# A change to a kernel

A Trainium2 kernel in raw Bass. Each change is traced through the code before it is run; then its result is given, and at the end why.

## The inputs

From the reference program:

~~~python
kernel_name = 'mk_adj_ffn_d2_adj_r2_7ddf5a'
~~~

The reference program's inputs, by name, type and shape:

~~~text
x: float32 [3327, 256]
adj: float32 [3327, 3327]
L0_gnn_weight: float32 [256, 256]
L0_gnn_bias: float32 [256]
L0_gnn_node_w: float32 [256, 1]
L0_gnn_edge_w: float32 [256, 256]
L0_ffn_Wg: float32 [256, 8]
L0_ffn_bg: float32 [8]
L0_ffn_W1: float32 [8, 256, 512]
L0_ffn_W3: float32 [8, 256, 512]
L0_ffn_W2: float32 [8, 512, 256]
L1_gnn_W: float32 [256, 256]
L1_gnn_b: float32 [256]
L1_ffn_gate_w: float32 [8, 256]
L1_ffn_w1: float32 [8, 1024, 256]
L1_ffn_b1: float32 [8, 1024]
L1_ffn_w2: float32 [8, 256, 1024]
L1_ffn_b2: float32 [8, 256]
~~~

## The kernel

This version passes the check below. Parts that the changes do not touch are left out, as marked.

~~~python
import concourse.bass as bass
from concourse import mybir
from contextlib import ExitStack
F32 = mybir.dt.float32
F32R = mybir.dt.float32r
F16 = mybir.dt.float16
BF16 = mybir.dt.bfloat16
I32 = mybir.dt.int32
ALU = mybir.AluOpType
ACT = mybir.ActivationFunctionType
AX = mybir.AxisListType.X
RMAX = bass.bass_isa.ReduceOp.max
RADD = bass.bass_isa.ReduceOp.add
P = 128
N = 3327
T = (N + P - 1) // P
# ... lines 17 to 19 left out
D = 256
KD = D // P
EPS = 1e-5
BIG = 2.0 ** 100
CH = 512
CHUNKS = [(c, min(CH, NP - c)) for c in range(0, NP, CH)]
NC = len(CHUNKS)
GROUPS = [(g, min(4, T - g)) for g in range(0, T, 4)]
NG = len(GROUPS)
GROUP = 2
NT = T // GROUP
assert NT * GROUP == T and GROUP * D == CH
E = 8
H0 = 512
H1 = 1024
# ... lines 35 to 45 stand in the diff
        step(t, t // 2, t % 2, False, t == count - 1)
def each(eng, lo, hi, step):
    turns = (hi - lo) // 3
    if turns > 1:
        with eng.Fori(0, turns) as i:
            for j in range(3):
                step(i * 3 + (lo + j))
    else:
        turns = 0
    for t in range(lo + 3 * turns, hi):
        step(t)
def known(t):
    return isinstance(t, int)
class Chain:
    def __init__(self, eng, sem):
        self.eng, self.sem, self.n = eng, sem, 0
# ... lines 62 to 66 left out
    def __init__(self, nc, ctx, name):
        self.nc, self.ctx, self.name, self.sems = nc, ctx, name, []
        ctx.callback(self.end)
    def sb(self, name, shape, dt=F32):
        return self.ctx.enter_context(self.nc.sbuf_tensor(f"{self.name}_{name}", shape, dt))
    def sem(self, name):
        self.sems.append(self.nc.alloc_semaphore(f"{self.name}_{name}"))
        return self.sems[-1]
    def end(self):
        self.nc.clear_and_free_semaphores(self.sems)
        self.nc.all_engine_barrier()
# ... lines 78 to 82 left out
    base = (T - 1) * P
# ... lines 84 to 88 left out
    for lo, hi, (sem, n) in ((0, mid, arrived[0]), (mid, T - 1, arrived[1]), (T - 1, T, arrived[2])):
        dve.wait_ge(sem, n)
        each(dve, lo, hi, lambda t: dve.bn_stats(ST[:, t, :], X[:, t, :]).then_inc(link.sem, 1))
    link.n = start + T
    dve.wait_ge(link.sem, link.n)
def row_statistics(dve, link, ST, MV, var_ready, std_ready):
    me, qe, mo, qo = (ST[:, :, k] for k in (1, 2, 4, 5))
    mean, rstd, var, tmp = (MV[:, k, :] for k in range(4))
# ... lines 97 to 104 left out
    link(dve.reciprocal(rstd, tmp))
    link(dve.tensor_tensor(tmp, rstd, rstd, ALU.mult))
    link(dve.tensor_tensor(tmp, tmp, var, ALU.mult))
    link(dve.tensor_scalar(tmp, tmp, -0.5, 1.5, ALU.mult, ALU.add))
    link(dve.tensor_tensor(rstd, rstd, tmp, ALU.mult))
# ... lines 110 to 115 stand in the diff
        X = s.sb("x", [P, T, D])
        MV = s.sb("mean_var", [P, 4, T])
        XS = s.sb("normed", [P, 2, D])
        XT = s.sb("normed_t", [P, 2, KD, P])
        EW = s.sb("edge_w", [P, KD, D])
        WN = s.sb("weight_node", [P, KD, D + 1])
        ID = s.sb("identity", [P, P])
# ... lines 123 to 125 left out
        HT, SUP, NATT = a["HT"], a["SUP"], a["NATT"]
# ... lines 127 to 132 left out
        consts = s.sem("constants_ready")
        var_ready, std_ready = s.sem("variance_ready"), s.sem("std_ready")
        normed, transposed, xt_ready = s.sem("normed"), s.sem("transposed"), s.sem("xt_ready")
# ... lines 136 to 138 left out
        with nc.Block() as block:
# ... lines 140 to 167 left out
                def norm(t, slot, first):
                    if not first:
                        dve.wait_ge(transposed, t - 1)
                    dve.tensor_scalar(XS[:, slot, :], X[:, t, :], MV[:, 0, bass.ds(t, 1)], MV[:, 1, bass.ds(t, 1)],
                                      ALU.subtract, ALU.mult).then_inc(normed, 1)
                def step(t, uses, slot, first, last):
                    if not known(t) or t + 2 < T:
                        norm(t + 2, slot, False)
                    dve.wait_ge(hi_ready, t * 2 + 1)
                    dve.tensor_copy(NL[:, bass.ds(t, 1)], bank[2 + slot][:, D:D + 1])
                    dve.tensor_tensor(SUP[:, t, 1, :], bank[2 + slot][:, 0:D], SUP[:, t, 0, :].bitcast(F32), ALU.subtract).then_inc(lo_ready, 1)
                    dve.wait_ge(hi_ready, t * 2 + 2)
                    dve.tensor_tensor(HT[:, 1, :, bass.ds(t * P, P)],
                                      bank[4 + slot][:, 0:D].rearrange("p (k n) -> p k n", k=KD),
                                      HT[:, 0, :, bass.ds(t * P, P)].bitcast(F32), ALU.subtract).then_inc(lo_ready, 1)
# ... lines 183 to 202 left out
                def copy_t(t, slot, first):
                    act.wait_ge(transposed, t + 1)
                    if not first:
                        act.wait_ge(projected, t - 1)
                    act.copy(XT[:, slot, :, :], bank[slot][:, 0:D].rearrange("p (k n) -> p k n", k=KD)).then_inc(xt_ready, 1)
                def step(t, uses, slot, first, last):
                    if not last:
                        copy_t(t + 1, 1 - slot, first and slot == 0)
                    act.wait_ge(projected, t + 1)
                    act.copy(SUP[:, t, 0, :], bank[2 + slot][:, 0:D]).then_inc(hi_ready, 1)
                    act.copy(HT[:, 0, :, bass.ds(t * P, P)],
                             bank[4 + slot][:, 0:D].rearrange("p (k n) -> p k n", k=KD)).then_inc(hi_ready, 1)
# ... lines 215 to 219 left out
            def _(pe):
                def flip(t, slot, first):
                    pe.wait_ge(normed, t + 1)
                    if not first:
                        pe.wait_ge(xt_ready, t - 1)
                    for k in range(KD):
                        last = pe.transpose(bank[slot][:, k * P:(k + 1) * P], XS[:, slot, k * P:(k + 1) * P], ID[:])
                    last.then_inc(transposed, 1)
                def step(t, uses, slot, first, last):
# ... lines 229 to 237 left out
                    for f in range(KD):
                        for k in range(KD):
                            ins = pe.matmul(bank[4 + slot][:, f * P:(f + 1) * P], EW[:, k, f * P:(f + 1) * P],
                                            XT[:, slot, k, :], start=k == 0, stop=k == KD - 1)
                    ins.then_inc(projected, 1)
                pe.wait_ge(consts, 2)
                flip(0, 0, True)
# ... lines 245 to 251 stand in the diff
        ADJ = a["ADJ"]
        NEG = s.sb("mask", [P, 2, NP], BF16)
        SC = s.sb("scores", [P, 2, NP])
        HS = s.sb("h_tile", [P, 2, 2, KD, P], F32R)
        PT = s.sb("probs_t", [P, 2, 2, CH], F32R)
        ID = s.sb("identity", [P, P])
        XB = s.sb("x", [P, 2, D])
        XO = s.sb("x_out", [P, 2, D])
        BB = s.sb("bias", [P, D])
        MX = s.sb("max", [P, 2, NC])
        TAKER = s.sb("wait_taker", [P, 2, NC])
        SM = s.sb("small", [P, 2, 6])
        consts = s.sem("constants_ready")
# ... lines 265 to 267 left out
        x_in = [s.sem(f"x_loaded{i}") for i in range(2)]
# ... lines 269 to 272 left out
        max_ready, out_part, out_ready = s.sem("max_ready"), s.sem("out_part"), s.sem("out_ready")
        flipped, hi_ready, lo_ready = s.sem("probs_transposed"), s.sem("probs_hi"), s.sem("probs_lo")
# ... lines 275 to 281 stand in the diff
        def half(slot, g):
            return (slot + g) % 2
        with nc.Block() as block:
            @block.sync
            def _(sp):
                sp.wait_ge(edge, 1)
                sp.dma_start(BB[:], a["bias"].partition_broadcast(P)).then_inc(bias_in, 16)
                def store(t, slot):
                    sp.wait_ge(out_ready, t + 1)
                    sp.dma_start(rows(a["x1"], t), XO[:, slot, :]).then_inc(x_out[slot], 16)
                def step(t, uses, slot, first, last):
                    if not first:
                        sp.wait_ge(mask_ready, t - 1)
                    base = (T - 1) * P
                    tail = ((0, TAIL_A), (TAIL_A, TAIL))
                    if last:
                        for lo, hi in tail:
                            sp.dma_start(ADJ[lo:hi, slot, 0:N], a["adj"][base + lo:base + hi, :]).then_inc(adj_in[slot], 16)
                    elif not first:
# ... lines 301 to 314 stand in the diff
            def _(pool):
                pool.memset(ID[:], 0.0).then_inc(consts, 1)
                pool.wait_ge(consts, 1)
                pool.affine_select(out=ID[:], in_=ID[:], compare_op=ALU.not_equal, fill=1.0, base=0,
                                   pattern=[[-1, P]], channel_multiplier=1).then_inc(consts, 1)
                pool.memset(ADJ[:, :, N:NP], 0.0).then_inc(edge, 1)
                def step(t, uses, slot, first, last):
                    if not first:
                        pool.wait_ge(adj_in[slot], uses * 16 + (16 if last else 0))
                        pool.wait_ge(masked, (t - 1) * NC)
                        pool.wait_ge(mask_out[slot], uses * 16)
# ... lines 326 to 335 stand in the diff
                    act.wait_ge(neg_max, t + 1)
                    act.activation(SC[:, slot, :], SC[:, slot, :], ACT.Exp, bias=SM[:, slot, 0:1],
                                   accum_out=SM[:, slot, 1:2]).then_inc(exp_done, 1)
                    for g, (g0, gn) in enumerate(GROUPS):
                        act.wait_ge(flipped, t * NG + g + 1)
# ... lines 341 to 347 left out
            def _(dve):
                def rest(t, slot, groups):
                    for g in groups:
                        g0, gn = GROUPS[g]
                        dve.wait_ge(hi_ready, t * NG + g + 1)
                        dve.tensor_tensor(PT[:, half(slot, g), 1, 0:gn * P], bank[4 + half(slot, g)][:, 0:gn * P],
                                          PT[:, half(slot, g), 0, 0:gn * P].bitcast(F32), ALU.subtract).then_inc(lo_ready, 1)
                def score(t, slot, first, midway=None):
# ... lines 356 to 371 left out
                    dve.tensor_scalar(SM[:, slot, 0:1], SM[:, slot, 2:3], -1.0, None, ALU.mult).then_inc(neg_max, 1)
                def step(t, uses, slot, first, last):
                    if last:
# ... lines 375 to 381 stand in the diff
                    dve.scalar_tensor_tensor(SM[:, slot, 5:6], SM[:, slot, 4:5], SM[:, slot, 3:4],
                                             NATT[:, bass.ds(t, 1)], ALU.mult, ALU.mult).then_inc(factor, 1)
# ... lines 384 to 390 stand in the diff
                    dve.wait_ge(x_ready, t + 1)
                    dve.scalar_tensor_tensor(XO[:, slot, :], bank[6 + slot][:, D:2 * D], SM[:, slot, 5:6],
                                             XO[:, slot, :], ALU.mult, ALU.add).then_inc(out_part, 1)
                    dve.wait_ge(out_part, t + 1)
# ... lines 395 to 404 stand in the diff
                    pe.wait_ge(h_ready, t + 1)
                    for c, (c0, cn) in enumerate(CHUNKS):
# ... lines 407 to 413 left out
                        for n, (hs, hm) in enumerate(parts):
                            for k in range(KD):
                                ins = pe.matmul(bank[c % 4][:, 0:cn], HS[:, slot, hs, k, :], HT[:, hm, k, c0:c0 + cn],
                                                start=n == 0 and k == 0, stop=n == 2 and k == KD - 1)
                        ins.then_inc(qk_done, 1)
                def flip(t, slot, g, first):
                    g0, gn = GROUPS[g]
                    if not (first and slot == 0 and g < 2):
                        pe.wait_ge(lo_ready, t * NG + g - 1)
                    for j in range(gn):
                        ins = pe.transpose(bank[4 + half(slot, g)][:, j * P:(j + 1) * P],
                                           SC[:, slot, (g0 + j) * P:(g0 + j + 1) * P], ID[:])
                    ins.then_inc(flipped, 1)
# ... lines 427 to 456 left out
def combine(nc, a, bank, x_in, gates, x_out, parts):
    with ExitStack() as ctx:
        s = Stage(nc, ctx, "comb1" if parts is not None else "comb2")
        X = s.sb("x", [P, T, D])
        Y = s.sb("y", [P, 2, T, D])
        edges = [0, 3, 9, 15, 21, 24, T]
        spans = list(zip(edges[:-1], edges[1:]))
        y_loaded = [[s.sem(f"y{k}_loaded{i}") for i in range(len(spans))] for k in range(2)]
        x_loaded = [s.sem(f"x_loaded{i}") for i in range(len(spans))]
        gated = [s.sem(f"y{k}_gated") for k in range(2)]
# ... lines 467 to 469 left out
        var_ready, std_ready = s.sem("variance_ready"), s.sem("std_ready")
        normed, hi_ready = s.sem("normed"), s.sem("hi_ready")
        if parts is not None:
            MV = s.sb("mean_var", [P, 4, T])
        def by_tile(dram):
            return dram.rearrange("(t p) d -> p t d", p=P)
        with nc.Block() as block:
# ... lines 477 to 513 left out
                def rest(n):
                    lo, hi = spans[n]
                    dve.wait_ge(hi_ready, n + 1)
                    dve.tensor_tensor(parts[:, lo:hi, 1, :], Y[:, 0, lo:hi, :], parts[:, lo:hi, 0, :], ALU.subtract)
# ... lines 518 to 525 left out
            def _(act):
                for n, (lo, hi) in enumerate(spans):
                    for k in range(2):
                        act.wait_ge(y_loaded[k][n], 16)
                        each(act, lo, hi, lambda t: act.mul(Y[:, k, t, :], Y[:, k, t, :], gates[:, k, bass.ds(t, 1)]).then_inc(gated[k], 1))
                if parts is None:
                    return
                square_root(act, MV, var_ready, std_ready)
# ... lines 534 to 554 stand in the diff
        SCAN = [s.sb(f"scan{i}", [P, E, T]) for i in range(3)]
        EX = [s.sb(f"per_expert{i}", [P, E]) for i in range(4)]
        SL, SI, QI = s.sb("slot", [P, 2, T]), s.sb("slot_int", [P, 2, T], I32), s.sb("place_int", [P, 2, T], I32)
        SF, QF = s.sb("slot_tile", [P, 2, T], BF16), s.sb("slot_place", [P, 2, T], BF16)
        OQ, OS = s.sb("hot_place", [P, 2, 2, GROUP, P], BF16), s.sb("hot_tile", [P, 2, 2, GROUP, S], BF16)
# ... lines 560 to 604 stand in the diff
                                   pattern=[[-P, T]], channel_multiplier=-1).then_inc(consts, 1)
                small = dict(allow_small_or_imprecise_dtypes=True)
                pool.iota(IE[:], [[1, E]], base=0, channel_multiplier=0, **small).then_inc(consts, 1)
                pool.iota(IK[:], [[P, T]], base=0, channel_multiplier=0, **small).then_inc(consts, 1)
                pool.iota(IQ[:], [[1, P]], base=0, channel_multiplier=0, **small).then_inc(consts, 1)
                pool.iota(IS[:], [[1, S]], base=0, channel_multiplier=0, **small).then_inc(consts, 1)
                pool.iota(ROW[:], [[P, S]], base=PAIR_ROWS + 1, channel_multiplier=1, **small).then_inc(consts, 1)
                pool.iota(TILE[:], [[T, 2], [1, T]], base=0, channel_multiplier=0, **small).then_inc(consts, 1)
# ... lines 613 to 638 stand in the diff
                pe.matmul(bank[7][:, 0:T * E], ONES[:], used, start=True, stop=True).then_inc(counted, 1)
                def invert(t, uses, slot, first, last):
                    pe.wait_ge(hot_ready, t + 1)
                    for n in range(2 * GROUP):
                        k, j = divmod(n, GROUP)
                        ins = pe.matmul(bank[0][:, 0:2 * S], OQ[:, slot, k, j, :], OV[:, slot, k, j, :, :].rearrange("p v s -> p (v s)"),
                                        start=first and slot == 0 and n == 0, stop=last and n == 2 * GROUP - 1)
                    ins.then_inc(hot_used, 1)
# ... lines 647 to 680 stand in the diff
                    return v.unsqueeze(1).to_broadcast([P, T, E])
                A, B, C = (w[:] for w in W3D)
                m = [TOP[:, 0, :], TOP[:, 1, :]]
                rest = LG[:]
# ... lines 685 to 699 left out
                link(dve.tensor_tensor(r["gates"][:, 1, :], r["gates"][:, 0, :], TOP[:, 3, :], ALU.mult))
# ... lines 701 to 767 left out
                link(dve.tensor_scalar(v1, v0, NP + 0.5, -float(NP), ALU.is_gt, ALU.mult))
                link(dve.scalar_tensor_tensor(v2, v0, -1.0, v1, ALU.add, ALU.add))
                link(dve.tensor_scalar(v1, v2, 0.0, None, ALU.max))
                link(dve.tensor_copy(r["tok"][:], v1))
class Weights:
# ... lines 773 to 786 stand in the diff
            sp.dma_start(self.BO[:], self.b_out.partition_broadcast(P)).then_inc(self.b_loaded, 16)
def experts(nc, a, bank, name, w, H, r):
    gated = w.b_in is None
    KH = H // P
    HB = H // CH
    WIN = 2 * H if gated else H
    assert WIN == 2 * CH
    WI, WO = w.WI, w.WO
    with ExitStack() as ctx:
        s = Stage(nc, ctx, name)
        ID = s.sb("identity", [P, P])
        XG = s.sb("x_gathered", [P, 2, D])
        TAKER = s.sb("wait_taker", [P, 2, 2])
        ZERO = s.sb("zero", [NP - N, D])
        XT = s.sb("x_t", [P, 2, 2, KD, P], F32R)
# ... lines 802 to 805 left out
        DVE_TAKER = s.sb("dve_wait_taker", [P, 1])
# ... lines 807 to 809 left out
        consts = s.sem("identity_ready")
# ... lines 811 to 813 left out
        x_flipped, xt_hi, xt_ready = s.sem("x_transposed"), s.sem("xt_hi"), s.sem("xt_ready")
# ... lines 815 to 829 left out
        with nc.Block() as block:
# ... lines 831 to 861 left out
                def step(t, uses, slot, first, last):
                    if nxt := ahead(t, uses, slot, 2):
                        gather(*nxt)
                    if before := ahead(t, uses, slot, -1):
                        scatter(*before)
                    if last:
                        scatter(t, uses, slot)
# ... lines 869 to 917 left out
                def step(t, uses, slot, first, last):
                    flip_hidden(t, uses, slot)
                    if nxt := ahead(t, uses, slot, 1):
                        first_layer(*nxt)
                    if nxt := ahead(t, uses, slot, 2):
                        flip_x(*nxt)
                    second_layer(t, uses, slot)
# ... lines 925 to 958 left out
                def step(t, uses, slot, first, last):
                    hidden_out(t, uses, slot)
                    nxt = ahead(t, uses, slot, 1)
                    if gated and nxt:
                        silu(*nxt)
                    if nxt := ahead(t, uses, slot, 2):
                        copy_x(*nxt)
# ... lines 966 to 973 left out
            def _(dve):
# ... lines 975 to 1053 left out
                if not gated:
                    dve.wait_ge(w.b_loaded, 32)
                hidden(0, 0, 0)
                load_expert(1, 0)
# ... lines 1058 to 1064 stand in the diff
    with ExitStack() as ctx:
        s = Stage(nc, ctx, "nbr")
        NEG = s.sb("mask", [P, 2, NP], BF16)
        ID, IDF = s.sb("identity", [P, P], BF16), s.sb("identity_f32", [P, P])
        AT = s.sb("adj_t", [P, 2, 8 * P], F16)
        WT = s.sb("w_t", [P, KD, D])
        BB = s.sb("bias", [P, D])
        XB, XO = s.sb("x", [P, 2, D]), s.sb("x_out", [P, 2, D])
        AGH, AG = s.sb("sum_hi", [P, 2, D]), s.sb("sum", [P, 2, D])
        AGT = s.sb("sum_t", [P, 2, KD, P])
        PRE = s.sb("before_relu", [P, 2, D])
        consts, w_loaded = s.sem("identity_ready"), s.sem("w_loaded")
        mask_in = [s.sem(f"mask_loaded{i}") for i in range(2)]
        x_loaded = [s.sem(f"x_loaded{i}") for i in range(2)]
        x_stored = [s.sem(f"x_stored{i}") for i in range(2)]
        flipped, at_ready, used = s.sem("mask_transposed"), s.sem("adj_t_ready"), s.sem("group_multiplied")
# ... lines 1081 to 1087 stand in the diff
            def _(sp):
                def store(t, slot):
                    sp.wait_ge(x_ready, t + 1)
                    sp.dma_start(a["x3"][bass.ds(t * P, P), :], XO[:, slot, :]).then_inc(x_stored[slot], 16)
                def step(t, uses, slot, first, last):
# ... lines 1093 to 1104 stand in the diff
            def _(pool):
                for n, i in enumerate((ID, IDF)):
                    pool.memset(i[:], 0.0).then_inc(consts, 1)
# ... lines 1108 to 1113 stand in the diff
                    g0, gn = GS[g]
                    if g == 0:
                        pe.wait_ge(mask_in[slot], (uses + 1) * 16)
                    if not (first and slot == 0 and g < 2):
                        pe.wait_ge(at_ready if g % 2 == 0 else at_odd, t * (G // 2) + g // 2)
                    for j in range(gn):
                        ins = pe.transpose(bf[g % 2][:, j * P:(j + 1) * P], NEG[:, slot, (g0 + j) * P:(g0 + j + 1) * P], ID[:])
                    ins.then_inc(flipped, 1)
# ... lines 1122 to 1158 left out
                flip(0, 0, 0, 0, True)
                pe.wait_ge(w_loaded, 32)
                tiles(pe, T, step)
            @block.scalar
# ... lines 1163 to 1168 stand in the diff
                        act.wait_ge(used, t * G + g - 1)
                    w = GS[g][1] * P
# ... lines 1171 to 1193 left out
            def _(dve):
# ... lines 1195 to 1200 left out
                def add(t, slot, first):
# ... lines 1202 to 1204 left out
                    dve.tensor_tensor(AG[:, slot, :], bank[2 + slot][:, D:2 * D], AGH[:, slot, :], ALU.add).then_inc(ag_ready, 1)
                def finish(t, uses, slot, first):
                    dve.wait_ge(out_done, t + 1)
                    dve.tensor_tensor(PRE[:, slot, :], bank[6 + slot][:, 0:D], BB[:], ALU.add).then_inc(pre_ready, 1)
# ... lines 1209 to 1231 stand in the diff
        def dram(name, shape, dt=F32):
            return nc.dram_tensor(name, shape, dt, kind="Internal").ap()
        def routing(name, keep):
            t = lambda what, shape, dt: keep.enter_context(nc.sbuf_tensor(f"{name}_{what}", shape, dt))
            return dict(gates=t("gates", [P, 2, T], F32), tok=t("tok", [P, S], I32), dst=t("dst", [P, S], I32),
                        expert=t("expert", [P, S], I32))
        a = dict(x=x, adj=adj, weight=weight, bias=bias, node_w=node_w, edge_w=edge_w, w_t=w_t, b=b)
        a["mask"] = dram("mask", [T, P, NP], BF16)
        for name in ("x1", "x2", "x3", "xn"):
# ... lines 1241 to 1269 stand in the diff
        e, n, m = w.shape
        return np.ascontiguousarray(w.reshape(e, n // P, P, m).transpose(2, 1, 0, 3).reshape(P, n // P, e * m))
    w13 = np.concatenate([i["L0_ffn_W1"], i["L0_ffn_W3"]], axis=2)
    return dict(
        x=i["x"], adj=i["adj"], weight=i["L0_gnn_weight"], bias=i["L0_gnn_bias"], node_w=i["L0_gnn_node_w"],
        edge_w=i["L0_gnn_edge_w"], wg=blocks(i["L0_ffn_Wg"][None]), bg=i["L0_ffn_bg"], w13=blocks(w13),
        w2=blocks(i["L0_ffn_W2"]), w_t=blocks(i["L1_gnn_W"].T[None]), b=i["L1_gnn_b"],
        gate_t=blocks(i["L1_ffn_gate_w"].T[None]), w1_t=blocks(i["L1_ffn_w1"].transpose(0, 2, 1)),
        b1=i["L1_ffn_b1"].reshape(E * H1 // P, P).T, w2_t=blocks(i["L1_ffn_w2"].transpose(0, 2, 1)), b2=i["L1_ffn_b2"].reshape(-1))
# ... lines 1279 to 1284 left out
    for name, value in layout({k: np.asarray(v) for k, v in inputs.items()}).items():
        value = np.ascontiguousarray(value)
# ... lines 1287 to 1292 left out
~~~

## The check

Each version is built for the chip and then run in the instruction-level simulator with its race detector on. The run must end, and the outputs must be finite and agree with the reference within bounds. A version can fail by a data race, a semaphore race, a deadlock, NaN or inf, wrong values, a read of memory that it has not written, or a refusal by the build. The simulator fills memory that was never written with NaN and refuses most reads of bytes that still belong to an earlier tile.

## Change 1, to the kernel above

~~~diff
--- before.py
+++ after.py
@@ -35,11 +35,11 @@
 PAIRS = 2 * N
 S = (PAIRS - E) // P + E
 PAIR_ROWS = 2 * NP
-def tiles(eng, count, step):
+def tiles(eng, count, step, head=2):
     turns = (count - 2) // 2
-    step(0, 0, 0, True, False)
-    step(1, 0, 1, True, False)
-    with eng.Fori(1, turns) as i:
+    for t in range(head):
+        step(t, t // 2, t % 2, t < 2, False)
+    with eng.Fori(head // 2, turns) as i:
         step(i * 2, i, 0, False, False)
         step(i * 2 + 1, i, 1, False, False)
     for t in range(2 * turns, count):
@@ -110,6 +110,91 @@
 def square_root(act, MV, var_ready, std_ready):
     act.wait_ge(var_ready, 1)
     act.activation(MV[:, 3, :], MV[:, 2, :], ACT.Sqrt).then_inc(std_ready, 1)
+class Gate:
+    NORM_STEPS = 8
+    PIECES = 4
+    def __init__(self, s, XO, gate_w, gate_b, LG, xn):
+        self.XO, self.gate_w, self.gate_b, self.LG, self.xn = XO, gate_w, gate_b, LG, xn
+        self.GW, self.GB = s.sb("gate_w", [P, E, D]), s.sb("gate_b", [P, E])
+        self.PR = s.sb("gate_products", [P, E, D])
+        self.XN = s.sb("x_normed", [P, 2, D])
+        self.ROW, self.MV = s.sb("row_sums", [P, 2, 6]), s.sb("mean_var", [P, 2, 2])
+        self.RS, self.C = s.sb("rstd", [P, 2, 4]), s.sb("constants", [P, 4])
+        self.TAKER, self.POOL_TAKER = s.sb("wait_taker", [P, 1]), s.sb("pool_wait_taker", [P, 1])
+        self.LS = s.sb("logit_sums", [P, 2, E])
+        self.w_loaded, self.w_ready = s.sem("gate_w_loaded"), s.sem("gate_w_ready")
+        self.sums_ready, self.stats_ready = s.sem("row_sums_ready"), s.sem("row_stats_ready")
+        self.norm_step, self.normed = s.sem("norm_step"), s.sem("normed")
+        self.product_ready, self.reduced = s.sem("products_ready"), s.sem("products_reduced")
+        self.logits_ready = s.sem("logits_ready")
+        self.xn_stored = [s.sem(f"normed_stored{i}") for i in range(2)]
+    def load(self, act):
+        flat = self.gate_w.rearrange("p k e -> (p k e)")
+        act.dma_start(self.PR[:].rearrange("p e d -> p (e d)"), flat.partition_broadcast(P)).then_inc(self.w_loaded, 16)
+        if self.gate_b is not None:
+            act.dma_start(self.GB[:], self.gate_b.partition_broadcast(P)).then_inc(self.w_loaded, 16)
+    def prepare(self, pool):
+        for k, value in enumerate((EPS, -1.0, -0.5, 1.5)):
+            pool.memset(self.C[:, k:k + 1], value).then_inc(self.w_ready, 1)
+        if self.gate_b is None:
+            pool.memset(self.GB[:], 0.0).then_inc(self.w_ready, 1)
+        pool.wait_ge(self.w_loaded, 16 if self.gate_b is None else 32)
+        raw = self.PR[:].rearrange("p e d -> p (e d)").rearrange("p (q k e) -> p e k q", k=KD, e=E)
+        for k in range(KD):
+            pool.tensor_copy(self.GW[:, :, k * P:(k + 1) * P], raw[:, :, k, :]).then_inc(self.w_ready, 1)
+        pool.wait_ge(self.w_ready, self.n_ready())
+    def n_ready(self):
+        return KD + 4 + (self.gate_b is None)
+    def stats(self, dve, t, slot):
+        dve.bn_stats(self.ROW[:, slot, :], self.XO[:, slot, :]).then_inc(self.sums_ready, 1)
+        dve.wait_ge(self.sums_ready, t + 1)
+        if not known(t) or t >= 2:
+            dve.wait_ge(self.normed, t - 1)
+        dve.memset(self.TAKER[:], 0.0)
+        dve.bn_aggr(self.MV[:, slot, :], self.ROW[:, slot, :]).then_inc(self.stats_ready, 1)
+    def norm(self, pool, t, uses, slot):
+        def link(ins):
+            ins.then_inc(self.norm_step, 1)
+            link.n += 1
+            pool.wait_ge(self.norm_step, t * self.NORM_STEPS + link.n)
+        link.n = 0
+        mean, var = self.MV[:, slot, 0:1], self.MV[:, slot, 1:2]
+        v, minus, r, tmp = (self.RS[:, slot, k:k + 1] for k in range(4))
+        eps, minus_one, minus_half, three_halves = (self.C[:, k:k + 1] for k in range(4))
+        pool.wait_ge(self.stats_ready, t + 1)
+        link(pool.tensor_tensor(v, var, eps, ALU.add))
+        link(pool.tensor_tensor(minus, mean, minus_one, ALU.mult))
+        link(pool.tensor_tensor(r, v, minus_half, ALU.pow))
+        link(pool.tensor_tensor(tmp, r, r, ALU.mult))
+        link(pool.tensor_tensor(tmp, tmp, v, ALU.mult))
+        link(pool.tensor_tensor(tmp, tmp, minus_half, ALU.mult))
+        link(pool.tensor_tensor(tmp, tmp, three_halves, ALU.add))
+        link(pool.tensor_tensor(r, r, tmp, ALU.mult))
+        if not known(t) or t >= 2:
+            pool.wait_ge(self.xn_stored[slot], uses * 16)
+        pool.tensor_tensor(self.POOL_TAKER[:], eps, eps, ALU.add)
+        pool.tensor_scalar(self.XN[:, slot, :], self.XO[:, slot, :], minus, r, ALU.add, ALU.mult).then_inc(self.normed, 1)
+        pool.wait_ge(self.normed, t + 1)
+        if not known(t) or t >= 1:
+            pool.wait_ge(self.reduced, t * self.PIECES)
+        pool.tensor_tensor(self.PR[:], self.XN[:, slot, :].unsqueeze(1).to_broadcast([P, E, D]), self.GW[:],
+                           ALU.mult).then_inc(self.product_ready, 1)
+    def store(self, sp, t, slot):
+        sp.wait_ge(self.normed, t + 1)
+        sp.dma_start(self.xn[bass.ds(t * P, P), :], self.XN[:, slot, :]).then_inc(self.xn_stored[slot], 16)
+    def reduce(self, dve, t, slot, piece):
+        n = E // self.PIECES
+        dve.wait_ge(self.product_ready, t + 1)
+        dve.tensor_reduce(out=self.LS[:, slot, piece * n:(piece + 1) * n], in_=self.PR[:, piece * n:(piece + 1) * n, :],
+                          axis=AX, op=ALU.add).then_inc(self.reduced, 1)
+    def logits(self, dve, t, slot):
+        if known(t):
+            dve.wait_ge(self.w_ready, self.n_ready())
+        dve.wait_ge(self.reduced, (t + 1) * self.PIECES)
+        dve.tensor_tensor(self.LG[:, t, :], self.LS[:, slot, :], self.GB[:], ALU.add).then_inc(self.logits_ready, 1)
+    def end(self, sp):
+        for slot in range(2):
+            sp.wait_ge(self.xn_stored[slot], T // 2 * 16)
 def project(nc, a, bank):
     with ExitStack() as ctx:
         s = Stage(nc, ctx, "proj")
@@ -245,7 +330,7 @@
                 pe.wait_ge(edge_in, 16)
                 pe.wait_ge(node_in, 32)
                 tiles(pe, T, step)
-def attend(nc, a, bank):
+def attend(nc, a, bank, gate_w, gate_b, LG):
     HT, SUP, NATT = a["HT"], a["SUP"], a["NATT"]
     with ExitStack() as ctx:
         s = Stage(nc, ctx, "attn")
@@ -275,7 +360,7 @@
         pv_group = s.sem("group_multiplied")
         factor, x_ready = s.sem("factor_ready"), s.sem("x_out_ready")
         x_out = [s.sem(f"x_stored{i}") for i in range(2)]
-        sums_ready = s.sem("sums_ready")
+        gate = Gate(s, XO, gate_w, gate_b, LG, a["xn"])
         def rows(dram, t):
             return dram[bass.ds(t * P, P), :]
         EARLY = 2
@@ -301,14 +386,17 @@
                         sp.dma_start(ADJ[:, slot, 0:N], rows(a["adj"], t)).then_inc(adj_in[slot], 16)
                     if not first:
                         store(t - 2, slot)
+                        gate.store(sp, t - 2, slot)
                     if last:
                         for lo, hi in tail:
                             sp.dma_start(XB[lo:hi, slot, :], a["x"][base + lo:base + hi, :]).then_inc(x_in[slot], 16)
                     else:
                         sp.dma_start(XB[:, slot, :], rows(a["x"], t)).then_inc(x_in[slot], 16)
                 tiles(sp, T, step)
-                store(T - 2, T % 2)
-                store(T - 1, (T - 1) % 2)
+                for t in (T - 2, T - 1):
+                    store(t, t % 2)
+                    gate.store(sp, t, t % 2)
+                gate.end(sp)
                 for slot in range(2):
                     sp.wait_ge(x_out[slot], T // 2 * 16)
             @block.gpsimd
@@ -326,10 +414,16 @@
                     pool.tensor_copy(HS[:, slot, :, :, :].rearrange("p a k n -> p (a k) n"),
                                      HT[:, :, :, bass.ds(t * P, P)].rearrange("p a k n -> p (a k) n").bitcast(F32)).then_inc(h_ready, 1)
                     pool.tensor_scalar(NEG[:, slot, :], ADJ[:, slot, :], BIG, -BIG, ALU.mult, ALU.add).then_inc(mask_ready, 1)
+                    if not known(t) or t >= 3:
+                        gate.norm(pool, t - 3, uses - 2 + slot, 1 - slot)
                 pool.wait_ge(edge, 1)
-                tiles(pool, T, step)
+                gate.prepare(pool)
+                tiles(pool, T, step, head=6)
+                for t in range(T - 3, T):
+                    gate.norm(pool, t, t // 2, t % 2)
             @block.scalar
             def _(act):
+                gate.load(act)
                 def step(t, uses, slot, first, last):
                     act.wait_ge(mask_ready, t + 1)
                     act.dma_start(a["mask"][t, :, :], NEG[:, slot, :]).then_inc(mask_out[slot], 16)
@@ -375,7 +469,12 @@
                         rest(t, slot, range(EARLY))
                     else:
                         score(t + 1, 1 - slot, first and slot == 0, lambda: rest(t, slot, range(EARLY)))
-                    rest(t, slot, range(EARLY, NG))
+                    for g in range(EARLY, NG):
+                        rest(t, slot, [g])
+                        if g - EARLY < Gate.PIECES and not (first and slot == 0):
+                            gate.reduce(dve, t - 1, 1 - slot, g - EARLY)
+                    if not (first and slot == 0):
+                        gate.logits(dve, t - 1, 1 - slot)
                     dve.wait_ge(exp_done, t + 1)
                     dve.reciprocal(SM[:, slot, 4:5], SM[:, slot, 1:2]).then_inc(factor, 1)
                     dve.wait_ge(factor, t * 2 + 1)
@@ -384,7 +483,7 @@
                     dve.wait_ge(x_in[slot], (uses + 1) * 16 + (16 if last else 0))
                     if not first:
                         dve.wait_ge(x_out[slot], uses * 16)
-                        dve.wait_ge(sums_ready, t - 1)
+                        dve.wait_ge(gate.normed, t - 1)
                     dve.tensor_tensor(XO[:, slot, :], XB[:, slot, :], BB[:], ALU.add).then_inc(x_ready, 1)
                     dve.wait_ge(factor, t * 2 + 2)
                     dve.wait_ge(pv_group, (t + 1) * NG)
@@ -395,10 +494,13 @@
                     dve.scalar_tensor_tensor(XO[:, slot, :], bank[6 + slot][:, 0:D], SM[:, slot, 5:6],
                                              XO[:, slot, :], ALU.mult, ALU.add).then_inc(out_ready, 1)
                     dve.wait_ge(out_ready, t + 1)
-                    dve.bn_stats(a["ST"][:, t, :], XO[:, slot, :]).then_inc(sums_ready, 1)
+                    gate.stats(dve, t, slot)
                 dve.wait_ge(bias_in, 16)
                 score(0, 0, True)
                 tiles(dve, T, step)
+                for piece in range(Gate.PIECES):
+                    gate.reduce(dve, T - 1, (T - 1) % 2, piece)
+                gate.logits(dve, T - 1, (T - 1) % 2)
             @block.tensor
             def _(pe):
                 def scores(t, slot, first, midway=None):
@@ -534,21 +636,15 @@
                 for lo, hi in spans:
                     act.wait_ge(normed, hi)
                     act.copy(parts[:, lo:hi, 0, :], Y[:, 0, lo:hi, :]).then_inc(hi_ready, 1)
-def route(nc, a, bank, name, x_in, gate_w, gate_b, r, w, X):
+def route(nc, bank, name, LG, r, w, load):
     with ExitStack() as ctx:
         s = Stage(nc, ctx, name)
-        MV = s.sb("mean_var", [P, 4, T])
-        XT = s.sb("normed_t", [P, 2, GROUP, KD, P])
-        GW = s.sb("gate_w", [P, KD, E])
-        GB = s.sb("gate_b", [P, E])
-        ID = s.sb("identity", [P, P])
         ONES = s.sb("ones", [P, P], BF16)
         BEFORE, USED = s.sb("before", [P, P], BF16), s.sb("pair_count", [P, T, E], BF16)
         VAL = s.sb("valid", [P, T])
         IE, IK, IQ = s.sb("iota_expert", [P, E]), s.sb("iota_tile", [P, T]), s.sb("iota_place", [P, P], BF16)
         IS, ROW = s.sb("iota_slot_tile", [P, S], BF16), s.sb("empty_row", [P, S])
         TILE, LOW = s.sb("pair_tile", [P, 2, T], BF16), s.sb("pair_low", [P, 1])
-        LG = s.sb("logits", [P, T, E])
         W3D = [s.sb(f"work{i}", [P, T, E]) for i in range(3)]
         OH = [s.sb(f"one_hot{i}", [P, T, E]) for i in range(2)]
         TOP = s.sb("top", [P, 4, T])
@@ -560,45 +656,22 @@
         OV = s.sb("hot_value", [P, 2, 2, GROUP, 2, S], BF16)
         EC = s.sb("expert_cmp", [P, S, E])
         V = [s.sb(f"value{i}", [P, S]) for i in range(3)]
-        edges = [0, 6, 12, 18, T]
-        spans = list(zip(edges[:-1], edges[1:]))
-        x_loaded = [s.sem(f"x_loaded{i}") for i in range(len(spans))]
-        gate_in = s.sem("gate_loaded")
         consts, c0 = s.sem("constants_ready"), s.sem("constants_begun")
         chain = s.sem("dve_chain")
-        var_ready, std_ready = s.sem("variance_ready"), s.sem("std_ready")
-        normed, transposed, xt_ready = s.sem("normed"), s.sem("transposed"), s.sem("xt_ready")
-        gated, logit_ready = s.sem("gated"), s.sem("logit_ready")
-        xn_stored = s.sem("normed_stored")
         diff_ready, exp_ready = s.sem("difference_ready"), s.sem("gate_exp_ready")
         used_ready, counted = s.sem("pairs_ready"), s.sem("pairs_counted")
         tile_hot, hot_ready, hot_used = s.sem("tile_one_hot"), s.sem("one_hots_ready"), s.sem("one_hots_used")
-        BLOCKS = [(j, k) for j in range(GROUP) for k in range(KD)]
-        NCONST = 12 if gate_b is None else 11
+        NCONST = 10
         with nc.Block() as block:
             @block.sync
             def _(sp):
-                view = x_in.rearrange("(t p) d -> p t d", p=P)
-                for sem, (lo, hi) in zip(x_loaded, spans):
-                    sp.dma_start(X[:, lo:hi, :], view[:, lo:hi, :]).then_inc(sem, 16)
-                sp.wait_ge(x_loaded[-1], 16)
-                w.load(sp)
-                out = a["xn"].rearrange("(t p) d -> p t d", p=P)
-                for lo, hi in spans:
-                    sp.wait_ge(normed, hi)
-                    sp.dma_start(out[:, lo:hi, :], X[:, lo:hi, :]).then_inc(xn_stored, 16)
-                sp.wait_ge(xn_stored, len(spans) * 16)
+                load(sp)
             @block.gpsimd
             def _(pool):
-                pool.memset(ID[:], 0.0).then_inc(c0, 1)
                 pool.memset(BEFORE[:], 1.0).then_inc(c0, 1)
                 pool.memset(VAL[:], 1.0).then_inc(c0, 1)
-                if gate_b is None:
-                    pool.memset(GB[:], 0.0).then_inc(consts, 1)
                 pool.memset(ONES[:], 1.0).then_inc(consts, 1)
-                pool.wait_ge(c0, 3)
-                pool.affine_select(out=ID[:], in_=ID[:], compare_op=ALU.not_equal, fill=1.0, base=0,
-                                   pattern=[[-1, P]], channel_multiplier=1).then_inc(consts, 1)
+                pool.wait_ge(c0, 2)
                 pool.affine_select(out=BEFORE[:], in_=BEFORE[:], compare_op=ALU.is_gt, fill=0.0, base=0,
                                    pattern=[[1, P]], channel_multiplier=-1).then_inc(consts, 1)
                 pool.affine_select(out=VAL[:], in_=VAL[:], compare_op=ALU.is_gt, fill=0.0, base=N,
@@ -613,26 +686,7 @@
                 pool.iota(LOW[:], [[0, 1]], base=1, channel_multiplier=1, **small).then_inc(consts, 1)
             @block.tensor
             def _(pe):
-                def flip(g):
-                    pe.wait_ge(normed, (g + 1) * GROUP)
-                    if g >= 2:
-                        pe.wait_ge(xt_ready, g - 1)
-                    for n, (j, k) in enumerate(BLOCKS):
-                        last = pe.transpose(bank[g % 2][:, n * P:(n + 1) * P],
-                                            X[:, g * GROUP + j, k * P:(k + 1) * P], ID[:])
-                    last.then_inc(transposed, 1)
                 pe.wait_ge(consts, NCONST)
-                flip(0)
-                pe.wait_ge(gate_in, 16 if gate_b is None else 32)
-                for g in range(NT):
-                    if g + 1 < NT:
-                        flip(g + 1)
-                    pe.wait_ge(xt_ready, g + 1)
-                    for n, (j, k) in enumerate(BLOCKS):
-                        tile = g * GROUP + j
-                        ins = pe.matmul(bank[2][:, tile * E:(tile + 1) * E], XT[:, g % 2, j, k, :], GW[:, k, :],
-                                        start=k == 0, stop=k == KD - 1)
-                    ins.then_inc(gated, 1)
                 pe.wait_ge(used_ready, 1)
                 used = USED[:].rearrange("p t e -> p (t e)")
                 pe.matmul(bank[6][:, 0:T * E], BEFORE[:], used, start=True, stop=True)
@@ -647,34 +701,12 @@
                 tiles(pe, NT, invert)
             @block.scalar
             def _(act):
-                act.dma_start(GW[:], gate_w).then_inc(gate_in, 16)
-                if gate_b is not None:
-                    act.dma_start(GB[:], gate_b.partition_broadcast(P)).then_inc(gate_in, 16)
-                square_root(act, MV, var_ready, std_ready)
-                def copy_t(t, uses, slot, first, last):
-                    act.wait_ge(transposed, t + 1)
-                    if not first:
-                        act.wait_ge(gated, t - 1)
-                    act.copy(XT[:, slot, :, :, :].rearrange("p j k n -> p (j k n)"), bank[slot][:, :]).then_inc(xt_ready, 1)
-                tiles(act, NT, copy_t)
                 act.wait_ge(diff_ready, 1)
                 act.activation(TOP[:, 3, :], TOP[:, 2, :], ACT.Exp).then_inc(exp_ready, 1)
             @block.vector
             def _(dve):
                 link = Chain(dve, chain)
-                row_statistics(dve, link, a["ST"], MV, var_ready, std_ready)
                 dve.wait_ge(consts, NCONST)
-                dve.wait_ge(gate_in, 16 if gate_b is None else 32)
-                def norm(t):
-                    dve.tensor_scalar(X[:, t, :], X[:, t, :], MV[:, 0, bass.ds(t, 1)], MV[:, 1, bass.ds(t, 1)],
-                                      ALU.subtract, ALU.mult).then_inc(normed, 1)
-                for sem, (lo, hi) in zip(x_loaded, spans):
-                    dve.wait_ge(sem, 16)
-                    each(dve, lo, hi, norm)
-                dve.wait_ge(gated, NT)
-                dve.tensor_tensor(LG[:], bank[2][:, 0:T * E].rearrange("p (t e) -> p t e", e=E),
-                                  GB[:].unsqueeze(1).to_broadcast([P, T, E]), ALU.add).then_inc(logit_ready, 1)
-                dve.wait_ge(logit_ready, 1)
                 def per_tile(v):
                     return v.unsqueeze(2).to_broadcast([P, T, E])
                 def per_expert(v):
@@ -773,14 +805,24 @@
     def __init__(self, nc, keep, name, w_in, w_out, b_in=None, b_out=None):
         s = Stage(nc, keep, name)
         self.w_in, self.w_out, self.b_in, self.b_out = w_in, w_out, b_in, b_out
-        self.WI, self.WO = s.sb("w_in", [P, KD, w_in.shape[2]]), s.sb("w_out", list(w_out.shape))
+        self.s = s
+        self.WI = s.sb("w_in", [P, KD, w_in.shape[2]])
         self.in_loaded, self.out_loaded = s.sem("w_in_loaded"), s.sem("w_out_loaded")
         if b_in is not None:
-            self.BI, self.BO = s.sb("b_in", list(b_in.shape)), s.sb("b_out", [P, E * D])
             self.b_loaded = s.sem("b_loaded")
+    def place_out(self, keep):
+        nc, name = self.s.nc, self.s.name
+        self.WO = keep.enter_context(nc.sbuf_tensor(f"{name}_w_out", list(self.w_out.shape), F32))
+        if self.b_in is not None:
+            self.BI = keep.enter_context(nc.sbuf_tensor(f"{name}_b_in", list(self.b_in.shape), F32))
+            self.BO = keep.enter_context(nc.sbuf_tensor(f"{name}_b_out", [P, E * D], F32))
     def load(self, sp):
+        self.load_in(sp)
+        self.load_out(sp)
+    def load_in(self, sp):
         for k in range(KD):
             sp.dma_start(self.WI[:, k, :], self.w_in[:, k, :]).then_inc(self.in_loaded, 16)
+    def load_out(self, sp):
         sp.dma_start(self.WO[:], self.w_out).then_inc(self.out_loaded, 16)
         if self.b_in is not None:
             sp.dma_start(self.BI[:], self.b_in).then_inc(self.b_loaded, 16)
@@ -1058,7 +1100,7 @@
                 load_expert(2, 1)
                 split_w_in(1, 2)
                 tiles(dve, S, step)
-def neighbours(nc, a, bank, XH):
+def neighbours(nc, a, bank, XH, gate_w, LG, w):
     GS = [(g, min(8, T - g)) for g in range(0, T, 8)]
     G = len(GS)
     assert G % 2 == 0
@@ -1081,7 +1123,7 @@
         at_odd = s.sem("adj_t_odd_ready")
         hi_ready, ag_ready, ag_flipped, agt_ready = s.sem("sum_hi_ready"), s.sem("sum_ready"), s.sem("sum_transposed"), s.sem("sum_t_ready")
         out_done, pre_ready, x_ready = s.sem("product_ready"), s.sem("pre_ready"), s.sem("x_ready")
-        sums_ready = s.sem("sums_ready")
+        gate = Gate(s, XO, gate_w, None, LG, a["xn"])
         bf = [bank[i][:, :].bitcast(BF16) for i in range(2)]
         with nc.Block() as block:
             @block.sync
@@ -1093,12 +1135,19 @@
                     if not first:
                         sp.wait_ge(flipped, (t - 1) * G)
                     sp.dma_start(NEG[:, slot, :], a["mask"][t, :, :]).then_inc(mask_in[slot], 16)
+                    if not known(t) or t >= 3:
+                        gate.store(sp, t - 3, 1 - slot)
                     if not first:
                         store(t - 2, slot)
                     sp.dma_start(XB[:, slot, :], a["x2"][bass.ds(t * P, P), :]).then_inc(x_loaded[slot], 16)
-                tiles(sp, T, step)
-                store(T - 2, 0)
-                store(T - 1, 1)
+                    if known(t) and t == 3:
+                        w.load_in(sp)
+                tiles(sp, T, step, head=4)
+                gate.store(sp, T - 3, (T - 3) % 2)
+                for t in (T - 2, T - 1):
+                    store(t, t % 2)
+                    gate.store(sp, t, t % 2)
+                gate.end(sp)
                 for slot in range(2):
                     sp.wait_ge(x_stored[slot], T // 2 * 16)
             @block.gpsimd
@@ -1108,6 +1157,8 @@
                     pool.wait_ge(consts, 2 * n + 1)
                     pool.affine_select(out=i[:], in_=i[:], compare_op=ALU.not_equal, fill=1.0, base=0,
                                        pattern=[[-1, P]], channel_multiplier=1).then_inc(consts, 1)
+                gate.prepare(pool)
+                tiles(pool, T, lambda t, uses, slot, first, last: gate.norm(pool, t, uses, slot))
             @block.tensor
             def _(pe):
                 def flip(t, uses, slot, g, first):
@@ -1163,6 +1214,7 @@
             def _(act):
                 act.dma_start(WT[:], a["w_t"]).then_inc(w_loaded, 16)
                 act.dma_start(BB[:], a["b"].partition_broadcast(P)).then_inc(w_loaded, 16)
+                gate.load(act)
                 def even(t, slot, g, first):
                     act.wait_ge(flipped, t * G + g + 1)
                     if not (first and slot == 0 and g < 2):
@@ -1209,23 +1261,34 @@
                     dve.wait_ge(x_loaded[slot], (uses + 1) * 16)
                     if not first:
                         dve.wait_ge(x_stored[slot], uses * 16)
-                        dve.wait_ge(sums_ready, t - 1)
+                        dve.wait_ge(gate.normed, t - 1)
                     dve.wait_ge(pre_ready, t + 1)
                     dve.scalar_tensor_tensor(XO[:, slot, :], PRE[:, slot, :], 0.0, XB[:, slot, :], ALU.max, ALU.add).then_inc(x_ready, 1)
                     dve.wait_ge(x_ready, t + 1)
-                    dve.bn_stats(a["ST"][:, t, :], XO[:, slot, :]).then_inc(sums_ready, 1)
+                    gate.stats(dve, t, slot)
                 def step(t, uses, slot, first, last):
                     very_first = first and slot == 0
                     if not very_first:
                         add(t - 1, 1 - slot, first)
                     odd(t, slot, 1, first)
+                    if not first:
+                        for piece in range(Gate.PIECES // 2):
+                            gate.reduce(dve, t - 2, slot, piece)
                     odd(t, slot, 3, first)
+                    if not first:
+                        for piece in range(Gate.PIECES // 2, Gate.PIECES):
+                            gate.reduce(dve, t - 2, slot, piece)
+                        gate.logits(dve, t - 2, slot)
                     if not very_first:
                         finish(t - 1, uses - (1 - slot), 1 - slot, first)
                     if last:
                         add(t, slot, False)
                         finish(t, uses, slot, False)
                 tiles(dve, T, step)
+                for t in (T - 2, T - 1):
+                    for piece in range(Gate.PIECES):
+                        gate.reduce(dve, t, t % 2, piece)
+                    gate.logits(dve, t, t % 2)
 def build(nc, x, adj, weight, bias, node_w, edge_w, wg, bg, w13, w2, w_t, b, gate_t, w1_t, b1, w2_t, b2, out, stop=99):
     with ExitStack() as ctx:
         bank = [ctx.enter_context(nc.psum_tensor(f"bank{i}", [P, CH], F32)) for i in range(8)]
@@ -1241,29 +1304,30 @@
             a[name] = dram(name, [NP, D])
         a["y"] = dram("y", [PAIR_ROWS + S * P, D])
         a["ST"] = ctx.enter_context(nc.sbuf_tensor("row_sums", [P, T, 6], F32))
+        r = routing("route", ctx)
+        LG = ctx.enter_context(nc.sbuf_tensor("logits", [P, T, E], F32))
         with ExitStack() as keep:
             a["ADJ"] = keep.enter_context(nc.sbuf_tensor("adj_tile", [P, 2, NP], F32))
             a["HT"] = keep.enter_context(nc.sbuf_tensor("h_t", [P, 2, KD, NP], F32R))
             a["SUP"] = keep.enter_context(nc.sbuf_tensor("support", [P, T, 2, D], F32R))
             a["NATT"] = keep.enter_context(nc.sbuf_tensor("node_attention", [P, T], F32))
             project(nc, a, bank)
-            attend(nc, a, bank)
-        for layer, (x_in, gate, gate_b, weights, H) in enumerate((
-                (a["x1"], wg, bg, (w13, w2), H0), (a["x3"], gate_t, None, (w1_t, w2_t, b1, b2), H1))):
+            attend(nc, a, bank, wg, bg, LG)
+        with ExitStack() as while_used:
+            w = Weights(nc, while_used, "w0", w13, w2)
+            w.place_out(while_used)
+            route(nc, bank, "gate0", LG, r, w, w.load)
+            experts(nc, a, bank, "ffn0", w, H0, r)
+        with ExitStack() as while_used:
+            w = Weights(nc, while_used, "w1", w1_t, w2_t, b1, b2)
             with ExitStack() as keep:
-                r = routing(f"route{layer}", keep)
-                with ExitStack() as while_used:
-                    w = Weights(nc, while_used, f"w{layer}", *weights)
-                    with ExitStack() as normed:
-                        X = normed.enter_context(nc.sbuf_tensor(f"x_normed{layer}", [P, T, D], F32))
-                        route(nc, a, bank, f"gate{layer}", x_in, gate, gate_b, r, w, X)
-                    experts(nc, a, bank, f"ffn{layer}", w, H, r)
-                if layer == 0:
-                    XH = keep.enter_context(nc.sbuf_tensor("normed_parts", [P, T, 2, D], F16))
-                    combine(nc, a, bank, x_in, r["gates"], a["x2"], XH)
-                    neighbours(nc, a, bank, XH)
-                else:
-                    combine(nc, a, bank, x_in, r["gates"], out, None)
+                XH = keep.enter_context(nc.sbuf_tensor("normed_parts", [P, T, 2, D], F16))
+                combine(nc, a, bank, a["x1"], r["gates"], a["x2"], XH)
+                neighbours(nc, a, bank, XH, gate_t, LG, w)
+            w.place_out(while_used)
+            route(nc, bank, "gate1", LG, r, w, w.load_out)
+            experts(nc, a, bank, "ffn1", w, H1, r)
+        combine(nc, a, bank, a["x3"], r["gates"], out, None)
 def layout(i):
     import numpy as np
     def blocks(w):
~~~

### Trace

1. The diff, hunk by hunk.
 - `tiles` gains `head`.
 - A new class `Gate` holds GW, GB, PR, XN, ROW, MV, RS, C, two takers, LS and 11 semaphores.
 - `attend`: `sums_ready` gives way to `Gate`. SP adds `gate.store(sp, t - 2, slot)`. Pool adds `gate.prepare` and `gate.norm(pool, t - 3, ...)` with `head=6`. Act adds `gate.load`. DVE adds `stats`, `reduce` and `logits`.
 - `route` loses normalisation, transposes and the bank 2 logits; c0 goes from 3 to 2 and NCONST becomes 10.
 - `Weights` splits allocation and loading.
 - `neighbours` gets `Gate`, SP `gate.store(sp, t - 3, 1 - slot)` with `head=4`, and `w.load_in`.
 - `build` makes `r` and LG permanent and reorders the weights.

2. `tiles` with T = 26: turns = 12. Head 2 gives 0, 1, then Fori(1, 12) gives 2..23, then 24, 25. Head 6 gives 0..5, then Fori(3, 12) gives 6..23. Head 4 gives 0..3, then 4..23. Each tile is visited once, and `first` stays `t < 2`. This closes.

3. Are the Pool indices in `attend` right? At t = 3, uses = 1, slot = 1: norm(0, uses 0, slot 0). At t = 6: norm(3, 1, 1). At t = 7: norm(4, 2, 0). At t = 25, uses 12, slot 1: norm(22, 11, 0). After the loop come 23, 24, 25. `norm_step` waits run t*8 + 1..8, in line with eight links per tile.

4. Does the space fit in `attend`? Bytes per partition:
 - Permanent: ST 624, routing 208 + 3*236 = 916, LG 832. Sum 2372.
 - ADJ 26624, HT 53248, SUP 53248, NATT 104. Sum 135596.
 - NEG 13312, SC 26624, HS 4096, PT 8192, ID 512, XB and XO 4096, BB 1024, MX, TAKER and SM 160. Sum 193612.
 - Gate: GW 8192, PR 8192, XN 2048, GB 32, the rest 184. Sum 212260.
 The Trainium skill's SBUF page gives about 208 KiB usable, about 212,800. It fits with about 550 bytes left; rounding each small tensor up to 32 bytes adds about 252 and still fits. Printed tensors only.

5. Names: in `attend` both the old `s.sb("wait_taker", [P, 2, NC])` and Gate's `s.sb("wait_taker", [P, 1])` become `attn_wait_taker`. Whether the builder minds a repeated name is not visible, so no verdict rests on it.

6. Gate weights: the DMA fills PR with w[q, k, e] in order (q k e), and the view `p e k q` puts it at GW[e, k*128+q], matching XN's column order. Pool waits for `w_loaded` 32 with a bias, 16 without. `n_ready` is 2 + 4 = 6 with a bias and 7 without, equal to the increments. PR is overwritten only after that wait. In `neighbours` DVE reads GB inside Fori without a `w_ready` wait, but `product_ready` comes from Pool after it passed its own wait. This closes.

7. `route` counts: the remaining `consts` increments are ONES, BEFORE, VAL and seven iotas, which make 10. c0 has two increments. LG is complete before the stage-end barrier.

8. Does XO survive until Pool reads it? DVE step t waits `gate.normed >= t - 1`, so tile t-2 is normalised before its slot is rewritten. MV is guarded by the same value in `stats`. The data are safe; whether the value can arrive is the next question.

9. Who raises `normed` to 1 in `attend`, and what must come before it? The only increment is in `norm`, and norm(0) stands at the end of Pool step 3. That step begins with:
 `pool.wait_ge(adj_in[slot], uses * 16 + (16 if last else 0))`
 With t = 3, slot 1, uses 1, this is `adj_in[1] >= 16`.

10. Who raises `adj_in[1]` to 16? SP's loads stand under `if last` and `elif not first`, so SP steps 0 and 1 issue none here. The first increment on slot 1 is in SP step 3: `sp.dma_start(ADJ[:, slot, 0:N], rows(a["adj"], t)).then_inc(adj_in[slot], 16)`. The consumer's target agrees: tile 2 wants adj_in[0] >= 16 and tile 3 wants adj_in[1] >= 16, each the first count of its slot.

11. Does SP reach step 3? SP step 2 waits mask_ready >= 1, loads adjacency tile 2, then runs `store(0, 0)`, which waits out_ready >= 1 and passes once tile 0 is finished. Next is `gate.store(sp, 0, 0)`, whose first line is `sp.wait_ge(self.normed, t + 1)`, that is normed >= 1. SP's stream stands there, with the tile 3 load still behind it.

12. The cycle: SP step 2 needs normed >= 1; that needs Pool step 3; that needs adj_in[1] >= 16; that needs SP step 3, behind SP step 2. Could Pool get to norm(0) sooner? Steps 0, 1 and 2 contain no norm because `t >= 3` is tested on known integers, and the `head=6` steps call it only from 3. Could a prefetch cover tile 3? `rows(a["adj"], t)` uses the same t as the step, so no.

13. Other engines do not loosen it. DVE step 2 also wants normed >= 1 before XO is rewritten, and stops too. Act waits for mask_ready >= 4 at its step 3. None of these writes adj_in in the printed lines.

14. `neighbours`, for comparison: Pool runs norm(t) in its own loop with no DMA input from SP other than through XO. SP step t waits for tile t-3 after loading mask t. norm(t-3) needs DVE finish(t-3), done in DVE step t-2, whose inputs SP issued earlier. There `store(t - 2)` waits for x_ready t-1, reached in DVE step t-1. No cycle appears, but this stage comes later than `attend`.

15. Weighing: the counts, layout and printed space close, and the repeated name is open only on the builder's side. The cycle in `attend` is met on every schedule, at the third tile, before any output exists. The forecast is that the kernel stops with SP on `normed` and Pool on `adj_in[1]`.

Verdict before the run: it deadlocks (chance of passing: 4 in 100).

### Result

The version was refused by the build.

~~~text
ValueError: Tensor name 'attn_wait_taker' already used (TensorDebugInfo(tensor_name='attn_wait_taker', format='NHC', shape=VecI64([128, 2, 7])))
  line 1315, in build: attend(nc, a, bank, wg, bg, LG)
  line 363, in attend: gate = Gate(s, XO, gate_w, gate_b, LG, a["xn"])
  line 123, in __init__: self.TAKER, self.POOL_TAKER = s.sb("wait_taker", [P, 1]), s.sb("pool_wait_taker", [P, 1])
  line 71, in sb: return self.ctx.enter_context(self.nc.sbuf_tensor(f"{self.name}_{name}", shape, dt))
~~~

## Trying a fix

Step 5 found this clash: the scores' `TAKER`, shape [128, 2, 7], already owns `attn_wait_taker`, and the name from `Gate.__init__` repeats it. `Gate` needs its own name. Steps 9 to 12 hold too: `gate.store(sp, t - 2, slot)` bars tile 3's load, so it must trail by three tiles.

~~~diff
--- before.py
+++ after.py
@@ -121,5 +121,5 @@
         self.ROW, self.MV = s.sb("row_sums", [P, 2, 6]), s.sb("mean_var", [P, 2, 2])
         self.RS, self.C = s.sb("rstd", [P, 2, 4]), s.sb("constants", [P, 4])
-        self.TAKER, self.POOL_TAKER = s.sb("wait_taker", [P, 1]), s.sb("pool_wait_taker", [P, 1])
+        self.TAKER, self.POOL_TAKER = s.sb("gate_wait_taker", [P, 1]), s.sb("pool_wait_taker", [P, 1])
         self.LS = s.sb("logit_sums", [P, 2, E])
         self.w_loaded, self.w_ready = s.sem("gate_w_loaded"), s.sem("gate_w_ready")
@@ -387,5 +387,6 @@
                     if not first:
                         store(t - 2, slot)
-                        gate.store(sp, t - 2, slot)
+                    if not known(t) or t >= 3:
+                        gate.store(sp, t - 3, 1 - slot)
                     if last:
                         for lo, hi in tail:
@@ -393,5 +394,6 @@
                     else:
                         sp.dma_start(XB[:, slot, :], rows(a["x"], t)).then_inc(x_in[slot], 16)
-                tiles(sp, T, step)
+                tiles(sp, T, step, head=4)
+                gate.store(sp, T - 3, (T - 3) % 2)
                 for t in (T - 2, T - 1):
                     store(t, t % 2)
~~~

The name becomes unique. SP step t now loads tile t before it waits for `normed` t - 2, which Pool step t raises, so the cycle opens. Stores 0 to 22 come in the steps and 23, 24, 25 after them, thirteen per slot, as `gate.end` expects. No space is added, but step 4 leaves only about 550 bytes before rounding. The Pool arithmetic and the race checks have not yet run, so passing is likely but open. Chance of passing: 66 in 100.

The patched version passed the check.

The run confirms that the renamed buffer gets past the build and that the whole patched version passes in the simulator; it was not run on a chip. The rename cures the fault for the check. The reordered stores were not tested alone, and no run showed the cycle that they address. They give up one step of earliness for each normalised tile stored inside `attend`'s SP steps. The change otherwise stays whole.

## Why change 1 failed

The rule comes from the message: a tensor name already used cannot be given again to `nc.sbuf_tensor` as this kernel calls it. `Stage.sb` builds a name from the stage's prefix and the caller's word, so two allocations in one stage need different words. Before the change, `attend` used the word `wait_taker` once. The helper class now brings its own words into a stage that it does not own.

The second fault rests on the code alone: a wait must not stand ahead of the DMA whose arrival the awaited engine needs before it can raise the count.

On a chip. The build refuses this version, so no program exists and nothing reaches a chip.

The trace in hindsight. Step 5 derived the exact collision and then dropped it with "so no verdict rests on it". It gave a refusal of repeated names no weight, and step 15 ranked a simulator hang above a build question that would be met earlier.

The printed code leans the other way. `combine` picks `"comb1"` or `"comb2"` for its two calls, and `experts` gives its two takers the names `wait_taker` and `dve_wait_taker`. These point to a need for distinct names, though only the message states the rule.

Steps 9 to 12 trace a cycle that holds in the printed lines, but no run reached it. The closing claim of step 15, that the kernel stops with SP on `normed`, is therefore false for this version. Step 13 also places the DVE too late: in step 1 `gate.reduce(dve, t - 1, 1 - slot, g - EARLY)` already waits for `product_ready` >= 1, which Pool raises only in norm(0), so the DVE would not reach step 2. Step 13 misplaces Act as well. The DVE would stop after group 2 of tile 1 with `lo_ready` at 10, while PE's flip of group 5 waits for 11, so by the printed lines Act would stand in its step 1 on `flipped` and not reach the wait for `mask_ready` >= 4.

To carry over. When a change makes a helper class allocate through a caller's existing stage, expand every prefixed tensor name in each caller and compare them. Rank a duplicate found there ahead of any fault that needs the program to run.
